# A change to a kernel

A Trainium2 kernel in raw Bass. Each change is traced through the code before it is run; then its result is given, and at the end why.

## The inputs

From the reference program:

~~~python
kernel_name = 'mk_adj_resnorm_d4_adj_r2_218b69'
~~~

The reference program's inputs, by name, type and shape:

~~~text
x: float32 [64, 128, 128]
adj: int32 [64, 128, 128]
nodemask: float32 [64, 128]
L0_gnn_W: float32 [128, 128]
L0_gnn_a: float32 [256, 1]
L1_gnn_Wq: float32 [128, 128]
L1_gnn_Wk: float32 [128, 128]
L1_gnn_Wv: float32 [128, 128]
L1_gnn_ln1_w: float32 [128]
L1_gnn_ln1_b: float32 [128]
L1_gnn_W1: float32 [128, 128]
L1_gnn_b1: float32 [128]
L1_gnn_ln2_w: float32 [128]
L1_gnn_ln2_b: float32 [128]
L1_gnn_W2: float32 [128, 128]
L1_gnn_b2: float32 [128]
L1_gnn_lnf_w: float32 [128]
L1_gnn_lnf_b: float32 [128]
L2_gnn_W_fwd: float32 [128, 128]
L2_gnn_W_bwd: float32 [128, 128]
L2_gnn_W_loop: float32 [128, 128]
L2_gnn_Wg_fwd: float32 [128, 128]
L2_gnn_Wg_bwd: float32 [128, 128]
L2_gnn_Wg_loop: float32 [128, 128]
L2_gnn_b_fwd: float32 [39, 128]
L2_gnn_b_bwd: float32 [39, 128]
L2_gnn_b_loop: float32 [1, 128]
L2_gnn_bg_fwd: float32 [39, 128]
L2_gnn_bg_bwd: float32 [39, 128]
L2_gnn_bg_loop: float32 [1, 128]
L3_gnn_W: float32 [128, 128]
L3_gnn_b: float32 [128]
L3_gnn_a: float32 [4, 64]
~~~

## The kernel

This version passes the check below. Parts that the changes do not touch are left out, as marked.

~~~python
from contextlib import ExitStack
import numpy as np
import concourse.bass as bass
from concourse import mybir
P = 128
GRAPHS = 64
PER_GROUP = 4
CHAINS = 4
GROUPS = GRAPHS // PER_GROUP
ROUNDS = GROUPS // CHAINS
PAIRS = CHAINS // 2
TURNS = GROUPS // 4 - 1
PITCH = 9
FIRST_PACE = 1.0
W = PER_GROUP * P
HEADS = 4
HEAD_C = P // HEADS
HS = HEAD_C + 1
ALPHA = 0.2
# ... lines 20 to 24 left out
I32 = mybir.dt.int32
ALU = mybir.AluOpType
ACT = mybir.ActivationFunctionType
AX_X = mybir.AxisListType.X
WEIGHTS = ["W0", "W0T", "Wq", "Wk", "WvT", "W1T", "W2T", "Wl", "WlT", "WgT", "W3", "W3T"]
# ... lines 30 to 52 stand in the diff
        vec["b_s1"][p] = -1.0 if p else 0.0
        vec["b_s2"][p] = -1.0 if p == 2 else 0.0
    return c
def split_vectors():
    s = np.zeros((P, 4), np.float32)
    for p in range(P):
        slot = p % 32
# ... lines 60 to 62 left out
        if slot < 24:
            part = (slot % 12) // HEADS
# ... lines 65 to 71 stand in the diff
        def chain_tiles(name, shape, dt=F32):
            return [sb(f"{name}{c}", shape, dt) for c in range(CHAINS)]
        def sem(name):
            return ctx.enter_context(nc.semaphore(name))
        bank_a = [ctx.enter_context(nc.psum_tensor(f"bank_a{c}", [P, W], F32)) for c in range(CHAINS)]
        bank_b = [ctx.enter_context(nc.psum_tensor(f"bank_b{c}", [P, W], F32)) for c in range(CHAINS)]
# ... lines 78 to 80 left out
        cst = sb("cst", [P, CONSTS])
# ... lines 82 to 88 left out
        slots0 = sb("slots0", [P, PER_GROUP, P])
        slots3 = sb("slots3", [P, PER_GROUP, P])
        kz3 = sb("kz3", [P, 1])
        ln_b_wide = sb("ln_b_wide", [P, 2, P])
        bias_f = sb("bias_f", [P, BIASES, P])
        bias_h = sb("bias_h", [P, BIASES, P], BF16)
        bias_r = sb("bias_r", [P, BIASES, P])
# ... lines 96 to 106 stand in the diff
        def col(name):
            k = COLUMNS.index(name)
            return cols[:, k:k + 1]
# ... lines 110 to 116 stand in the diff
        x0 = chain_tiles("x0", [P, PER_GROUP, P])
        adj = chain_tiles("adj", [P, PER_GROUP, P], I32)
        x1 = chain_tiles("x1", [P, PER_GROUP, P])
        x2 = chain_tiles("x2", [P, PER_GROUP, P])
        x3 = chain_tiles("x3", [P, PER_GROUP, P])
        xo = chain_tiles("xo", [P, PER_GROUP, P])
        xb = chain_tiles("xb", [P, PER_GROUP, P])
        xT = chain_tiles("xT", [P, PER_GROUP, P])
        val = chain_tiles("val", [P, PER_GROUP, P])
        qT = chain_tiles("qT", [P, PER_GROUP, P])
        sc = chain_tiles("sc", [P, PER_GROUP, P])
        pr = chain_tiles("pr", [P, PER_GROUP, P])
        pT = chain_tiles("pT", [P, PER_GROUP, P])
        t1 = chain_tiles("t1", [P, PER_GROUP, P])
        t2 = chain_tiles("t2", [P, PER_GROUP, P])
        h3 = chain_tiles("h3", [P, PER_GROUP, HEADS, HS])
        pos_m1 = chain_tiles("pos_m1", [P, PER_GROUP, P], BF16)
# ... lines 134 to 141 left out
        e_lhs = chain_tiles("e_lhs", [P, P], BF16)
        e_row = chain_tiles("e_row", [P, P], BF16)
# ... lines 144 to 149 stand in the diff
        def per_graph(tile):
            return tile[:, :].unsqueeze(2).broadcast_to([P, PER_GROUP, P])
# ... lines 152 to 155 left out
        def bank(banks, c):
            return banks[c][:, :].rearrange("p (g k) -> p g k", g=PER_GROUP)
# ... lines 158 to 178 stand in the diff
        class Turn:
            def __init__(self, eng, q, k):
                self.eng, self.q, self.k = eng, q, k
                self.chains = (0, 1) if k % 2 == 0 else (2, 3)
                self.known = {}
            def times(self, factor, plus):
                if isinstance(self.q, int):
                    return factor * (2 * self.q + self.k) + plus
                if (factor, plus) not in self.known:
                    self.known[factor, plus] = self.eng.snap(self.q * (2 * factor) + (factor * self.k + plus))
                return self.known[factor, plus]
            def group(self, c):
                return self.times(2, c % 2 + 1)
            def pair(self):
# ... lines 193 to 198 stand in the diff
                if "load" not in self.known:
                    self.known["load"] = self.eng.to_reg(self.q * 16 + 16 * (self.k // 2 + 1))
                return self.known["load"]
        def side_by_side(first, second):
            due = [next(first, None), next(second, None)]
            halves = (first, second)
# ... lines 205 to 212 stand in the diff
            side_by_side(first(Turn(eng, TURNS, 1)), second(Turn(eng, TURNS, 0)))
            side_by_side(iter(()), second(Turn(eng, TURNS, 1)))
# ... lines 215 to 217 left out
        def _(sp):
            for dst, src in ((cst, const_d), (wts, w_d), (cols, col_d), (spl, split_d), (rows, row_d)):
                sp.dma_start(dst[:], src).then_inc(params_loaded, 16)
# ... lines 221 to 226 stand in the diff
                    sp.wait_ge(params_loaded, 16 * 5)
                    sp.wait_ge(S["l0_res"], done[c])
                    sp.wait_ge(S["masks"], done[c])
                    at = bass.ds(r * (CHAINS * PER_GROUP) + (CHAINS + c) * PER_GROUP, PER_GROUP)
                    sp.dma_start(x0[c][:], x_d[:, at, :]).then_inc(x_loaded[c], 16)
                    sp.dma_start(adj[c][:], adj_d[:, at, :]).then_inc(adj_loaded[c], 16)
        @block.vector
        def _(dve):
            steps = [0]
            def prep(ins):
                steps[0] += 1
                ins.then_inc(S["prep_step"], 1)
                dve.wait_ge(S["prep_step"], steps[0])
# ... lines 240 to 242 left out
            prep(v.memset(a3s[:], 0.0))
# ... lines 244 to 250 stand in the diff
                prep(v.tensor_copy(a0s[:, part:part + 1], col("a0_src")))
# ... lines 252 to 257 left out
            prep(v.tensor_copy(ln_b_wide[:, 0, :], col("ln1_b").broadcast_to([P, P])))
# ... lines 259 to 266 stand in the diff
            prep(v.tensor_scalar(qk[:], bank_a[0][:, 0:P], float(P) ** -0.5, None, ALU.mult))
            prep(v.tensor_copy(gate[:], bank_a[0][:, P:2 * P]))
# ... lines 269 to 277 stand in the diff
            prep(v.scalar_tensor_tensor(bias_l[:], bias_h[:], vec("b_s2"), bias_r[:], ALU.mult, ALU.add))
            prep(v.tensor_scalar(bias_parts[:], bias_l[:], vec("b_keep"), None, ALU.mult))
            prepared["all"] = steps[0]
            def every(u, name, after, op):
                for c in u.chains:
                    for s in after:
                        dve.wait_ge(S[s], u.group(c))
                    op(c).then_inc(S[name], 1)
            def split(u, layer, k, at, src, dst):
                yield at
                every(u, f"{layer}_eh", [f"{layer}_ef"], lambda c: v.tensor_copy(e_h[c][:], e_f[c][:]))
                yield at + 1
                every(u, f"{layer}_er", [f"{layer}_eh"], lambda c: v.scalar_tensor_tensor(
                    e_r[c][:], e_h[c][:], spl[:, k:k + 1], e_f[c][:], ALU.mult, ALU.add))
                yield at + 2
                every(u, f"{layer}_eh2", [f"{layer}_er"], lambda c: v.tensor_copy(e_h2[c][:], e_r[c][:]))
                yield at + 3
                every(u, f"{layer}_parts", [f"{layer}_eh2"], lambda c: v.scalar_tensor_tensor(
                    e_parts[c][:], e_h2[c][:], spl[:, k + 1:k + 2], e_r[c][:], ALU.mult, ALU.add))
                yield at + 4
                every(u, f"{layer}_row", [f"{layer}_parts"], lambda c: v.tensor_scalar(
                    e_row[c][:], e_parts[c][:], vec(dst), vec(src), ALU.mult, ALU.add))
                every(u, f"{layer}_lhs", [f"{layer}_parts"], lambda c: v.tensor_scalar(
                    e_lhs[c][:], e_parts[c][:], vec(src), vec(dst), ALU.mult, ALU.add))
# ... lines 302 to 321 left out
            def first(u):
                yield 0
                for c in u.chains:
                    dve.wait_ge(adj_loaded[c], u.load())
                    v.tensor_scalar(pos_m1[c][:], adj[c][:], 0.0, -1.0, ALU.is_gt, ALU.add).then_inc(S["pos_mask"], 1)
                yield 3
                for c in u.chains:
                    v.tensor_scalar(zero_m[c][:], adj[c][:], 0.0, -1.0, ALU.is_equal, ALU.mult)
                    v.tensor_scalar(one_half[c][:], adj[c][:], 1.0, 0.5, ALU.is_equal, ALU.mult)
                    v.tensor_scalar(one_m1[c][:], adj[c][:], 1.0, -1.0, ALU.is_equal, ALU.add).then_inc(S["masks"], 1)
                yield from split(u, "l0", 0, 4, "src0", "dst0")
                yield 12
                every(u, "l0_leaky", ["l0_relu"], lambda c: v.tensor_tensor(sc[c][:], bank(bank_a, c), sc[c][:], ALU.add))
# ... lines 335 to 341 stand in the diff
                yield from layer_norm(u, "na", "l0_res", 24, lambda c: t2[c], lambda c: x1[c])
# ... lines 343 to 349 stand in the diff
                yield from layer_norm(u, "nb", "l1_gated", 41, lambda c: t1[c], lambda c: t2[c], 4 * EPS)
                yield 49
                every(u, "n1_gated", ["n1_th"], lambda c: v.scalar_tensor_tensor(
                    t2[c][:], t1[c][:], 1.0, bank(bank_b, c), ALU.add, ALU.mult))
# ... lines 354 to 366 stand in the diff
                    at = 22 + PITCH * g
                    yield at
                    for c in u.chains:
                        dve.wait_ge(S["h_relu"], u.head_tile(g, c))
                        v.tensor_tensor(sc[c][:], bank(bank_a, c), sc[c][:], ALU.add).then_inc(S["h_leaky"], 1)
                    yield at + 1
                    for c in u.chains:
                        dve.wait_ge(S["h_leaky"], u.head_tile(g, c))
                        v.tensor_reduce(nmax[c][:], sc[c][:], AX_X, ALU.max, negate=True).then_inc(S["h_max"], 1)
                    heads = {c: bank_b[c][:, 0:HEADS * HS].rearrange("p (h k) -> p h k", h=HEADS) for c in u.chains}
                    yield at + 7
                    for c in u.chains:
                        dve.wait_ge(S["h_pv"], u.head_tile(g, c))
                        v.reciprocal(rsum[c][:].unsqueeze(2), heads[c][:, :, HEAD_C:HS]).then_inc(S["h_rs"], 1)
                    yield at + 8
                    for c in u.chains:
                        dve.wait_ge(S["h_rs"], u.head_tile(g, c))
# ... lines 384 to 390 stand in the diff
            pool.wait_ge(S["prep_pow"], 1)
            pool.wait_ge(S["prep_step"], prepared["all"])
            row_wide = [P, PER_GROUP, P]
            def add_to(u, name, after, dst, a, b, op=ALU.add):
                for c in u.chains:
                    pool.wait_ge(S[after], u.group(c))
                    nc.gpsimd.tensor_tensor(dst[c][:], a(c), b(c), op).then_inc(S[name], 1)
            def spread(u, layer, selector):
                add_to(u, f"{layer}_rhs", f"{layer}_row", e_rhs,
                       lambda c: e_row[c][:].unsqueeze(1).broadcast_to([P, 4, P]), lambda c: selector[:], ALU.mult)
            def rstd_of(u, norm):
                k = u.chains[0] // 2
                pool.wait_ge(S[norm + "_veps"], u.pair())
# ... lines 404 to 413 stand in the diff
                rstd_of(u, "na")
                yield 30
                add_to(u, "xb_ready", "na_x", xb, lambda c: x1[c][:], lambda c: row("lnf_b").unsqueeze(1).broadcast_to(row_wide))
                yield 43
                rstd_of(u, "nb")
                yield 52
                rstd_of(u, "nc")
                yield 59
                rstd_of(u, "nd")
                yield 61
                add_to(u, "n3_w", "nd_x", t1, lambda c: t1[c][:], lambda c: row("lnf_w").unsqueeze(1).broadcast_to(row_wide), ALU.mult)
                yield 62
                add_to(u, "l1_res", "n3_w", t2, lambda c: t1[c][:], lambda c: xb[c][:])
                yield 65
                rstd_of(u, "ne")
            def second(u):
                yield 9
# ... lines 431 to 441 stand in the diff
                    nc.gpsimd.tensor_tensor(t1[c][:], t1[c][:], x3[c][:], ALU.add).then_inc(S["l3_res"], 1)
# ... lines 443 to 445 left out
                for c in u.chains:
                    pool.wait_ge(stored[c], u.load())
            run(pool, first, second)
        @block.scalar
        def _(act):
            act.wait_ge(S["prep_step"], prepared["all"])
            def move(u, name, after, dst, src, func=ACT.Copy, **kw):
                for c in u.chains:
                    act.wait_ge(S[after], u.group(c))
                    nc.scalar.activation(dst(c), src(c), func, **kw).then_inc(S[name], 1)
            def a_bank(c):
# ... lines 457 to 465 stand in the diff
                    last.then_inc(S[layer + "_h"], 1)
            def first(u):
                yield 2
                move(u, "l0_xT", "l0_xTp", lambda c: xT[c][:], a_bank)
                yield 3
                move(u, "l0_ef", "l0_ep", lambda c: e_f[c][:], lambda c: bank_a[c][:, 0:P])
                yield 4
# ... lines 473 to 480 stand in the diff
                weigh(u, "l0")
                yield 21
                move(u, "l0_act", "l0_h", lambda c: t2[c][:], lambda c: t1[c][:], ACT.Exp, bias=-1.0)
                yield 29
                move(u, "l1_xT", "l1_xTp", lambda c: xT[c][:], a_bank)
                yield 30
                move(u, "l1_qT", "l1_qTp", lambda c: qT[c][:], b_bank)
# ... lines 488 to 499 stand in the diff
                weigh(u, "l1")
                yield 39
                move(u, "l1_act", "l1_h", lambda c: t2[c][:], lambda c: t1[c][:], ACT.Tanh, scale=0.5)
                yield 46
                move(u, "n1_xT", "n1_xTp", lambda c: xT[c][:], a_bank)
                yield 48
# ... lines 506 to 516 stand in the diff
                move(u, "l3_ef", "l3_ep", lambda c: e_f[c][:], lambda c: bank_a[c][:, 0:P], ACT.Identity, bias=kz3[:, 0:1])
                yield 15
                move(u, "l3_h", "l3_hp", lambda c: h3[c][:, :, :, 0:HEAD_C],
                     lambda c: bank_b[c][:, :].rearrange("p (g h k) -> p g h k", g=PER_GROUP, h=HEADS))
                for g in range(PER_GROUP):
                    at = 22 + PITCH * g
                    yield at - 1
                    for c in u.chains:
                        act.wait_ge(S["h_z"], u.head_tile(g, c))
# ... lines 526 to 533 stand in the diff
                        nc.scalar.activation(pT[c][:], a_bank(c), ACT.Copy).then_inc(S["h_pT"], 1)
# ... lines 535 to 545 stand in the diff
            t = nc.tensor
            pe.wait_ge(params_loaded, 16 * 5)
            pe.wait_ge(S["prep_step"], prepared["operands"])
# ... lines 549 to 557 left out
            def cut(banks, c, g):
                return banks[c][:, g * P:(g + 1) * P]
# ... lines 560 to 566 left out
            def project(u, name, after, banks, weights, bias=None):
                for c in u.chains:
# ... lines 569 to 573 left out
                    for g in range(PER_GROUP):
                        last = t.matmul(cut(banks, c, g), xT[c][:, g, :], weights, start=bias is None and g == 0,
                                        stop=g == PER_GROUP - 1, skip_group_check=True)
                    last.then_inc(S[name], 1)
            def logits(u, name, after, slots):
                for c in u.chains:
                    for s in after:
                        pe.wait_ge(S[s], u.group(c))
                    for g in range(PER_GROUP):
                        last = t.matmul(bank_a[c][:, 0:P], slots[:, g, :], xT[c][:, g, :], start=g == 0, stop=g == PER_GROUP - 1)
                    last.then_inc(S[name], 1)
            def attend(u, layer):
                for c in u.chains:
# ... lines 587 to 595 stand in the diff
                for c in u.chains:
                    pe.wait_ge(x_loaded[c], u.load())
                    for g in range(PER_GROUP):
                        last = t.transpose(cut(bank_a, c, g), x0[c][:, g, :], ident)
                    last.then_inc(S["l0_xTp"], 1)
                yield 2
                logits(u, "l0_ep", ["l0_xT"], slots0)
                yield 3
# ... lines 604 to 613 stand in the diff
                attend(u, "l0")
                yield 28
                transposes(u, "l1_xTp", ["na_x", "l0_rs"], x1)
                yield 29
                for c in u.chains:
                    pe.wait_ge(S["l1_xT"], u.group(c))
                    pe.wait_ge(S["l0_h"], u.group(c))
                    t.matmul(bank_b[c][:, :], qk[:], flat(xT[c]), start=True, stop=True).then_inc(S["l1_qTp"], 1)
# ... lines 622 to 637 left out
                project(u, "n1_hp", ["n1_xT", "l1_h"], bank_b, w1a[:], bias=0)
                yield 54
# ... lines 640 to 651 stand in the diff
                    for g in range(PER_GROUP):
                        last = t.matmul(cut(bank_b, c, g), one_half[c][:, g, :], t2[c][:, g, :], start=True, stop=True)
                    last.then_inc(S["l2_out"], 1)
# ... lines 655 to 659 left out
                for g in range(PER_GROUP):
                    at = 22 + PITCH * g
# ... lines 662 to 672 left out
                    for c in u.chains:
                        pe.wait_ge(S["h_exp"], u.head_tile(g, c))
                        for h in range(HEADS):
                            last = t.transpose(cut(bank_a, c, h), pr[c][:, h, :], ident)
                        last.then_inc(S["h_pTp"], 1)
                    yield at + 6
                    for c in u.chains:
                        pe.wait_ge(S["h_pT"], u.head_tile(g, c))
                        if g == 0:
                            pe.wait_ge(S["l3_h"], u.group(c))
                        else:
                            pe.wait_ge(S["h_out"], u.head_tile(g - 1, c))
                        for h in range(HEADS):
                            last = t.matmul(bank_b[c][:, h * HS:(h + 1) * HS], pT[c][:, h, :], h3[c][:, g, h, :], start=True, stop=True)
# ... lines 687 to 693 stand in the diff
    def f(name):
        return np.asarray(inputs[name])
    arrays = {
# ... lines 697 to 706 left out
        "rows_in": np.ascontiguousarray(np.broadcast_to(np.stack([
            f("L1_gnn_b1"), f("L1_gnn_b2"), f("L2_gnn_b_loop")[0], f("L2_gnn_bg_loop")[0], f("L3_gnn_b"),
# ... lines 709 to 714 stand in the diff
    out = nc.dram_tensor("out", (P, GRAPHS, P), F32, kind="ExternalOutput").ap()
# ... lines 716 to 718 left out
~~~

## The check

Each version is built for the chip and then run in the instruction-level simulator with its race detector on. The run must end, and the outputs must be finite and agree with the reference within bounds. A version can fail by a data race, a semaphore race, a deadlock, NaN or inf, wrong values, a read of memory that it has not written, or a refusal by the build. The simulator fills memory that was never written with NaN and refuses most reads of bytes that still belong to an earlier tile.

## Change 1, to the kernel above

~~~diff
--- before.py
+++ after.py
@@ -30,23 +30,25 @@
 COLUMNS = ["a0_src", "a0_dst", "ln1_w", "ln1_b", "ln2_w", "ln2_b", "a3_src", "a3_dst", "b3"]
 ROWS = ["b1", "b2", "b_loop", "bg_loop", "b3", "lnf_w", "lnf_b"]
 VECTORS = ["s1", "s2", "src0", "dst0", "src3", "dst3", "b_s1", "b_s2", "b_keep"]
-CONSTS = P + HEADS + 2 * W + len(VECTORS)
+CONSTS = P + HEADS + W + len(VECTORS)
 BIASES = 5
+FIRST_REL = 2
+RELS = 39
+SCAN = PER_GROUP
+SCANS = GRAPHS // SCAN
 def constants():
     c = np.zeros((P, CONSTS), np.float32)
     c[:, :P] = np.eye(P)
     for h in range(HEADS):
         c[h * HEAD_C:(h + 1) * HEAD_C, P + h] = 1
-    sel0 = c[:, P + HEADS:P + HEADS + W].reshape(P, PER_GROUP, P)
-    sel3 = c[:, P + HEADS + W:P + HEADS + 2 * W].reshape(P, HEADS, P)
-    vec = {name: c[:, P + HEADS + 2 * W + k] for k, name in enumerate(VECTORS)}
+    sel3 = c[:, P + HEADS:P + HEADS + W].reshape(P, HEADS, P)
+    vec = {name: c[:, P + HEADS + W + k] for k, name in enumerate(VECTORS)}
     for p in range(P):
-        g, slot = divmod(p, 32)
+        slot = p % 32
         if slot < 24:
             sel3[p, slot % HEADS] = 1
             vec["src3" if slot < 12 else "dst3"][p] = 1
         if slot < 6:
-            sel0[p, g] = 1
             vec["src0" if slot < 3 else "dst0"][p] = 1
     for p in range(3):
         vec["b_keep"][p] = 1
@@ -65,7 +67,7 @@
             s[p, 2] = -1.0 if part else 0.0
             s[p, 3] = -1.0 if part == 2 else 0.0
     return s
-def graph_layers_kernel(nc, x_d, adj_d, w_d, col_d, row_d, const_d, split_d, out_d):
+def graph_layers_kernel(nc, x_d, adj_d, w_d, col_d, row_d, const_d, split_d, rel_w_d, rel_b_d, out_d):
     with ExitStack() as ctx:
         def sb(name, shape, dt=F32):
             return ctx.enter_context(nc.sbuf_tensor(name, shape, dt))
@@ -96,11 +98,17 @@
         bias_l = sb("bias_l", [P, BIASES, P])
         bias_parts = sb("bias_parts", [P, BIASES, P], BF16)
         ones_h = sb("ones_h", [P, P], BF16)
-        ones_col = sb("ones_col", [P, 1])
         big_gat = sb("big_gat", [P, P], BF16)
         big_att = sb("big_att", [P, P], BF16)
-        sel0 = sb("sel0", [P, PER_GROUP, P], BF16)
         sel3 = sb("sel3", [P, HEADS, P], BF16)
+        rel_w = sb("rel_w", [P, 4, P])
+        rel_b = sb("rel_b", [P, 4, P])
+        scan = [sb(f"scan{k}", [P, SCAN, P], I32) for k in range(2)]
+        rel_id = sb("rel_id", [P, 1])
+        scan_max = sb("scan_max", [P, SCANS])
+        any_max = sb("any_max", [P, 1])
+        top = sb("top", [1, 1])
+        flag = sb("flag", [1, 1], I32)
         half_pow = sb("half_pow", [P, 2 * PER_GROUP])
         def wt(name):
             return wts[:, WEIGHTS.index(name), :]
@@ -110,7 +118,7 @@
         def row(name):
             return rows[:, ROWS.index(name), :]
         def vec(name):
-            k = P + HEADS + 2 * W + VECTORS.index(name)
+            k = P + HEADS + W + VECTORS.index(name)
             return cst[:, k:k + 1]
         ident = cst[:, 0:P]
         head_of = cst[:, P:P + HEADS]
@@ -144,6 +152,7 @@
         e_rhs = chain_tiles("e_rhs", [P, 4, P], BF16)
         nmax = chain_tiles("nmax", [P, PER_GROUP])
         rsum = chain_tiles("rsum", [P, PER_GROUP])
+        rowsum = chain_tiles("rowsum", [P, PER_GROUP])
         stats = [sb(f"stats{k}", [P, 2, 2, 2, 3]) for k in range(PAIRS)]
         veps = [sb(f"veps{k}", [P, 2 * PER_GROUP]) for k in range(PAIRS)]
         rstd = [sb(f"rstd{k}", [P, 2, PER_GROUP]) for k in range(PAIRS)]
@@ -158,21 +167,28 @@
         def flat(tile):
             return tile[:].rearrange("p a k -> p (a k)")
         params_loaded = sem("params_loaded")
+        rel_w_loaded = sem("rel_w_loaded")
+        scan_loaded = [sem(f"scan_loaded{k}") for k in range(2)]
+        rel_adj_loaded = sem("rel_adj_loaded")
+        rel_b_loaded = sem("rel_b_loaded")
         x_loaded = [sem(f"x_loaded{c}") for c in range(CHAINS)]
         adj_loaded = [sem(f"adj_loaded{c}") for c in range(CHAINS)]
         stored = [sem(f"stored{c}") for c in range(CHAINS)]
-        names = """n1_gated h_z h_relu l0_relu prep_step prep_pe prep_pow
+        names = """n1_gated h_z h_relu l0_relu l0_leaky prep_step prep_pe prep_pow
             pos_mask masks
             l0_xTp l0_xT l0_ep l0_valp l0_val l0_ef l0_z
-            l1_xTp l1_xT l1_qTp l1_qT l1_sp l1_valp l1_val l1_shift
-            n1_xTp n1_xT n1_hp n1_th n2_xTp n2_xT n2_hp xb_ready n3_scaled n3_w
+            l1_xTp l1_xT l1_qTp l1_qT l1_sp l1_valp l1_val
+            n1_xTp n1_xT n1_hp n1_th n2_xTp n2_xT n2_hp xb_ready n3_w
             l2_xTp l2_xT l2_hp l2_gp l2_th l2_v l2_out l2_res
-            l3_xTp l3_xT l3_ep l3_hp l3_h l3_ef l3_out l3_res
-            h_leaky h_max h_sub h_exp h_pTp h_pT h_pv h_rs h_out""".split()
+            l3_xTp l3_xT l3_ep l3_hp l3_h l3_ef l3_res
+            h_leaky h_max h_exp h_pTp h_pT h_pv h_rs h_out""".split()
+        names += """scan_step scan_row flag_set
+            rel_adjTp rel_adjT rel_hTp rel_hT rel_gp rel_g rel_zero
+            rel_id_set rel_u rel_th rel_a rel_v rel_mm rel_out rel_extra rel_added""".split()
         for layer in ("l0", "l3"):
             names += [f"{layer}_{s}" for s in ("eh", "er", "eh2", "parts", "lhs", "row", "rhs")]
         for layer in ("l0", "l1"):
-            names += [f"{layer}_{s}" for s in ("leaky", "max", "sub", "exp", "pTp", "pT", "pv", "rs", "h", "act", "gated", "res")]
+            names += [f"{layer}_{s}" for s in ("max", "exp", "pTp", "pT", "pv", "rs", "h", "act", "gated", "res")]
         for norm in ("na", "nb", "nc", "nd", "ne", "nf", "ng"):
             names += [f"{norm}_{s}" for s in ("stats", "veps", "rstd", "x")]
         S = {name: sem(name) for name in names}
@@ -193,6 +209,17 @@
                 return self.times(1, 1)
             def head_tile(self, g, c):
                 return self.times(2 * PER_GROUP, 2 * g + c % 2 + 1)
+            def nth(self, c, per_group, k, step=None):
+                at = self.times(2 * per_group, (c % 2) * per_group + k + 1)
+                return at if step is None else self.eng.to_reg(step + at)
+            def graphs(self, c):
+                if isinstance(self.q, int):
+                    at = (2 * (2 * self.q + self.k) + c % 2) * PER_GROUP
+                    return slice(at, at + PER_GROUP)
+                return bass.ds(self.q * (4 * PER_GROUP) + (2 * self.k + c % 2) * PER_GROUP, PER_GROUP)
+            def loads(self, c, per_group, step=None):
+                at = self.times(32 * per_group, 16 * (c % 2) * per_group + 16)
+                return at if step is None else self.eng.to_reg(step * 16 + at)
             def load(self):
                 if isinstance(self.q, int):
                     return 16 * (self.q + self.k // 2 + 1)
@@ -205,8 +232,12 @@
             while due[0] is not None or due[1] is not None:
                 k = 0 if due[1] is None or (due[0] is not None and due[0] * FIRST_PACE <= due[1]) else 1
                 due[k] = next(halves[k], None)
-        def run(eng, first, second):
-            side_by_side(first(Turn(eng, 0, 0)), iter(()))
+        other_rels = {}
+        def run(eng, first, second, look=iter(())):
+            side_by_side(first(Turn(eng, 0, 0)), look)
+            if eng is not nc.gpsimd:
+                eng.wait_ge(S["flag_set"], 1)
+                other_rels[eng] = eng.value_load(flag[0:1, 0:1], min_val=0, max_val=1)
             with eng.Fori(0, TURNS) as q:
                 side_by_side(first(Turn(eng, q, 1)), second(Turn(eng, q, 0)))
                 side_by_side(first(Turn(eng, q, 2)), second(Turn(eng, q, 1)))
@@ -221,6 +252,11 @@
             for c in range(CHAINS):
                 sp.dma_start(x0[c][:], x_d[:, c * PER_GROUP:(c + 1) * PER_GROUP, :]).then_inc(x_loaded[c], 16)
                 sp.dma_start(adj[c][:], adj_d[:, c * PER_GROUP:(c + 1) * PER_GROUP, :]).then_inc(adj_loaded[c], 16)
+            sp.dma_start(rel_w[:], rel_w_d).then_inc(rel_w_loaded, 16)
+            for k in range(SCANS):
+                if k >= 2:
+                    sp.wait_ge(S["scan_step"], k - 1)
+                sp.dma_start(scan[k % 2][:], adj_d[:, k * SCAN:(k + 1) * SCAN, :]).then_inc(scan_loaded[k % 2], 16)
             with sp.Fori(0, ROUNDS - 1) as r:
                 done = [sp.to_reg(r * CHAINS + (c + 1)) for c in range(CHAINS)]
                 for c in range(CHAINS):
@@ -244,7 +280,6 @@
             prep(v.memset(slots0[:], 0.0))
             prep(v.memset(slots3[:], 0.0))
             prep(v.memset(ones_h[:], 1.0))
-            prep(v.memset(ones_col[:], 1.0))
             for c in range(CHAINS):
                 prep(v.memset(h3[c][:, :, :, HEAD_C:HS], 1.0))
             for part in range(3):
@@ -259,8 +294,7 @@
             prep(v.tensor_copy(ln_b_wide[:, 1, :], col("ln2_b").broadcast_to([P, P])))
             prep(v.tensor_scalar(big_gat[:], ident, NEG_GAT, None, ALU.mult))
             prep(v.tensor_scalar(big_att[:], ident, NEG_ATT, None, ALU.mult))
-            prep(v.tensor_copy(sel0[:], cst[:, P + HEADS:P + HEADS + W].rearrange("p (a k) -> p a k", a=4)))
-            prep(v.tensor_copy(sel3[:], cst[:, P + HEADS + W:P + HEADS + 2 * W].rearrange("p (a k) -> p a k", a=4)))
+            prep(v.tensor_copy(sel3[:], cst[:, P + HEADS:P + HEADS + W].rearrange("p (a k) -> p a k", a=4)))
             prep(v.tensor_copy(bias_f[:, 2:5, :], rows[:, 2:5, :]))
             prepared["operands"] = steps[0]
             dve.wait_ge(S["prep_pe"], 1)
@@ -269,9 +303,9 @@
             for k, b in enumerate(("b1", "b2")):
                 prep(v.tensor_tensor(bias_f[:, k, :], bank_a[0][:, (2 + k) * P:(3 + k) * P], row(b), ALU.add))
             for g in range(PER_GROUP):
-                prep(v.tensor_copy(slots0[:, g, 32 * g:32 * g + 32], bank_b[0][:, 0:32]))
-                prep(v.tensor_copy(slots3[:, g, 32 * g:32 * g + 32], bank_b[0][:, 32:64]))
-            prep(v.tensor_copy(kz3[:], bank_b[0][:, 64:65]))
+                prep(v.tensor_scalar(slots0[:, g, 32 * g:32 * g + 32], bank_b[0][:, 0:32], ALPHA, None, ALU.mult))
+                prep(v.tensor_scalar(slots3[:, g, 32 * g:32 * g + 32], bank_b[0][:, 32:64], ALPHA, None, ALU.mult))
+            prep(v.tensor_scalar(kz3[:], bank_b[0][:, 64:65], ALPHA, None, ALU.mult))
             prep(v.tensor_copy(bias_h[:], bias_f[:]))
             prep(v.scalar_tensor_tensor(bias_r[:], bias_h[:], vec("b_s1"), bias_f[:], ALU.mult, ALU.add))
             prep(v.tensor_copy(bias_h[:], bias_r[:]))
@@ -335,7 +369,7 @@
                 yield 13
                 every(u, "l0_max", ["l0_leaky"], lambda c: v.tensor_reduce(nmax[c][:], sc[c][:], AX_X, ALU.max, negate=True))
                 yield 19
-                every(u, "l0_rs", ["l0_pv"], lambda c: v.reciprocal(rsum[c][:], bank_a[c][:, 0:PER_GROUP]))
+                every(u, "l0_rs", ["l0_exp"], lambda c: v.reciprocal(rsum[c][:], rowsum[c][:]))
                 yield 22
                 every(u, "l0_gated", ["l0_act"], lambda c: v.scalar_tensor_tensor(
                     t2[c][:], t2[c][:], 1.0, t1[c][:], ALU.min, ALU.max))
@@ -343,7 +377,7 @@
                 yield 32
                 every(u, "l1_max", ["l1_sp"], lambda c: v.tensor_reduce(nmax[c][:], bank(bank_a, c), AX_X, ALU.max, negate=True))
                 yield 37
-                every(u, "l1_rs", ["l1_pv"], lambda c: v.reciprocal(rsum[c][:], bank_a[c][:, 0:PER_GROUP]))
+                every(u, "l1_rs", ["l1_exp"], lambda c: v.reciprocal(rsum[c][:], rowsum[c][:]))
                 yield 40
                 every(u, "l1_gated", ["l1_act"], lambda c: v.scalar_tensor_tensor(
                     t1[c][:], t2[c][:], 1.0, t1[c][:], ALU.add, ALU.mult))
@@ -354,13 +388,70 @@
                 yield from layer_norm(u, "nc", "n1_gated", 50, lambda c: t2[c], lambda c: t1[c], 4 * EPS)
                 yield from layer_norm(u, "nd", "n2_hp", 57, lambda c: bank(bank_b, c), lambda c: t1[c])
                 yield from layer_norm(u, "ne", "l1_res", 63, lambda c: t2[c], lambda c: x2[c])
+            def look():
+                for k in range(SCANS):
+                    yield 2 * k + 5
+                    dve.wait_ge(scan_loaded[k % 2], 16 * (k // 2 + 1))
+                    v.tensor_reduce(scan_max[:, k:k + 1], scan[k % 2][:].rearrange("p a k -> p (a k)"), AX_X,
+                                    ALU.max).then_inc(S["scan_step"], 1)
+                yield 38
+                dve.wait_ge(S["scan_step"], SCANS)
+                v.tensor_reduce(any_max[:], scan_max[:], AX_X, ALU.max).then_inc(S["scan_step"], 1)
+                yield 44
+                dve.wait_ge(S["scan_row"], 1)
+                v.tensor_reduce(top[:], bank_a[2][0:1, 0:P], AX_X, ALU.max).then_inc(S["scan_step"], 1)
+                dve.wait_ge(S["scan_step"], SCANS + 2)
+                v.tensor_scalar(flag[:], top[:], float(FIRST_REL - 1), None, ALU.is_gt).then_inc(S["flag_set"], 1)
+            def relations(u, c):
+                adj_r = scan[0][:]
+                dve.wait_ge(rel_adj_loaded, u.loads(c, 1))
+                v.tensor_copy(xb[c][:], adj_r)
+                v.memset(x3[c][:], 0.0).then_inc(S["rel_zero"], 1)
+                dve.wait_ge(S["rel_zero"], u.group(c))
+                v.memset(rel_id[:], float(FIRST_REL)).then_inc(S["rel_id_set"], 1)
+                with dve.Fori(0, RELS) as r:
+                    id_set = u.nth(c, RELS + 1, 0, r)
+                    used, done = ([u.nth(c, times, d, r * 2) for d in range(2)] for times in (2 * RELS + 1, 2 * RELS))
+                    loaded = u.loads(c, RELS, r)
+                    dve.wait_ge(S["rel_id_set"], id_set)
+                    dve.wait_ge(rel_b_loaded, loaded)
+                    dve.wait_ge(S["rel_g"], u.nth(c, 2, 1))
+                    dve.wait_ge(S["rel_adjT"], u.group(c))
+                    for d, (h, g, a) in enumerate(((val, qT, x1), (sc, pr, None))):
+                        def wide(k):
+                            return rel_b[:, 2 * d + k, :].unsqueeze(1).broadcast_to([P, PER_GROUP, P])
+                        if d == 1:
+                            dve.wait_ge(S["rel_v"], done[0])
+                        v.tensor_tensor(t1[c][:], g[c][:], wide(1), ALU.add).then_inc(S["rel_u"], 1)
+                        dve.wait_ge(S["rel_mm"], used[d])
+                        v.tensor_tensor(pT[c][:], h[c][:], wide(0), ALU.add).then_inc(S["rel_a"], 1)
+                        v.tensor_scalar(xb[c][:], a[c][:] if a else adj_r, rel_id[:, 0:1], 0.5, ALU.is_equal, ALU.mult)
+                        dve.wait_ge(S["rel_a"], done[d])
+                        dve.wait_ge(S["rel_th"], done[d])
+                        v.scalar_tensor_tensor(pT[c][:], t1[c][:], 1.0, pT[c][:], ALU.add, ALU.mult).then_inc(S["rel_v"], 1)
+                    dve.wait_ge(S["rel_v"], done[1])
+                    v.tensor_scalar(rel_id[:], rel_id[:], 1.0, None, ALU.add).then_inc(S["rel_id_set"], 1)
             def second(u):
                 yield 4
                 every(u, "l2_v", ["l2_th", "l2_hp"], lambda c: v.scalar_tensor_tensor(
                     t2[c][:], t1[c][:], 1.0, bank(bank_b, c), ALU.add, ALU.mult))
+                yield 4.5
+                with dve.If(other_rels[dve] > 0):
+                    for c in u.chains:
+                        relations(u, c)
                 yield 6
-                every(u, "l2_res", ["l2_out"], lambda c: v.scalar_tensor_tensor(
-                    t1[c][:], bank(bank_b, c), 0.0, x2[c][:], ALU.max, ALU.add))
+                def residual():
+                    every(u, "l2_res", ["l2_out"], lambda c: v.scalar_tensor_tensor(
+                        t1[c][:], bank(bank_b, c), 0.0, x2[c][:], ALU.max, ALU.add))
+                with dve.If(other_rels[dve] > 0):
+                    for c in u.chains:
+                        dve.wait_ge(S["l2_out"], u.group(c))
+                        dve.wait_ge(S["rel_extra"], u.group(c))
+                        v.tensor_tensor(bank(bank_b, c), bank(bank_b, c), x3[c][:], ALU.add).then_inc(S["rel_added"], 1)
+                    dve.wait_ge(S["rel_added"], u.group(u.chains[1]))
+                    residual()
+                with dve.Else():
+                    residual()
                 yield from layer_norm(u, "nf", "l2_res", 7, lambda c: t1[c], lambda c: x3[c])
                 yield from split(u, "l3", 2, 14, "src3", "dst3")
                 for g in range(PER_GROUP):
@@ -384,7 +475,7 @@
                         v.tensor_tensor(t1[c][:, g, :].rearrange("p (h k) -> p h k", h=HEADS), heads[c][:, :, 0:HEAD_C],
                                         rsum[c][:].unsqueeze(2).broadcast_to([P, HEADS, HEAD_C]), ALU.mult).then_inc(S["h_out"], 1)
                 yield from layer_norm(u, "ng", "l3_res", 22 + PITCH * 3 + 10, lambda c: t1[c], lambda c: xo[c])
-            run(dve, first, second)
+            run(dve, first, second, look())
         @block.gpsimd
         def _(pool):
             nc.gpsimd.memset(half_pow[:], -0.5).then_inc(S["prep_pow"], 1)
@@ -404,10 +495,6 @@
                 nc.gpsimd.tensor_tensor(rstd[k][:].rearrange("p a g -> p (a g)"), veps[k][:], half_pow[:],
                                         ALU.pow).then_inc(S[norm + "_rstd"], 1)
             def first(u):
-                yield 9
-                spread(u, "l0", sel0)
-                yield 14
-                add_to(u, "l0_sub", "l0_max", sc, lambda c: sc[c][:], lambda c: per_graph(nmax[c]))
                 yield 23
                 add_to(u, "l0_res", "l0_gated", t2, lambda c: t2[c][:], lambda c: x0[c][:])
                 yield 26
@@ -431,11 +518,6 @@
                 rstd_of(u, "nf")
                 yield 19
                 spread(u, "l3", sel3)
-                for g in range(PER_GROUP):
-                    yield 22 + PITCH * g + 2
-                    for c in u.chains:
-                        pool.wait_ge(S["h_max"], u.head_tile(g, c))
-                        nc.gpsimd.tensor_tensor(sc[c][:], sc[c][:], per_graph(nmax[c]), ALU.add).then_inc(S["h_sub"], 1)
                 yield 22 + PITCH * 3 + 9
                 for c in u.chains:
                     pool.wait_ge(S["h_out"], u.head_tile(PER_GROUP - 1, c))
@@ -457,9 +539,17 @@
                 return bank(bank_a, c)
             def b_bank(c):
                 return bank(bank_b, c)
+            def soften(u, layer, src):
+                for c in u.chains:
+                    act.wait_ge(S[layer + "_max"], u.group(c))
+                    for g in range(PER_GROUP):
+                        last = nc.scalar.activation(pr[c][:, g, :], src(c)[:, g, :], ACT.Exp, bias=nmax[c][:, g:g + 1],
+                                                    accum_out=rowsum[c][:, g:g + 1])
+                    last.then_inc(S[layer + "_exp"], 1)
             def weigh(u, layer):
                 for c in u.chains:
                     act.wait_ge(S[layer + "_rs"], u.group(c))
+                    act.wait_ge(S[layer + "_pv"], u.group(c))
                     for g in range(PER_GROUP):
                         last = nc.scalar.activation(t1[c][:, g, :], bank_b[c][:, g * P:(g + 1) * P], ACT.Copy,
                                                     scale=rsum[c][:, g:g + 1])
@@ -473,8 +563,8 @@
                 move(u, "l0_val", "l0_valp", lambda c: val[c][:], b_bank, ACT.Identity, bias=1.0)
                 yield 11
                 move(u, "l0_relu", "l0_z", lambda c: sc[c][:], a_bank, ACT.Relu, scale=1 / ALPHA - 1)
-                yield 15
-                move(u, "l0_exp", "l0_sub", lambda c: pr[c][:], lambda c: sc[c][:], ACT.Exp, scale=ALPHA)
+                yield 14
+                soften(u, "l0", lambda c: sc[c])
                 yield 17
                 move(u, "l0_pT", "l0_pTp", lambda c: pT[c][:], a_bank)
                 yield 20
@@ -488,12 +578,7 @@
                 yield 32
                 move(u, "l1_val", "l1_valp", lambda c: val[c][:], b_bank)
                 yield 33
-                for c in u.chains:
-                    act.wait_ge(S["l1_max"], u.group(c))
-                    for g in range(PER_GROUP):
-                        last = nc.scalar.activation(pr[c][:, g, :], bank_a[c][:, g * P:(g + 1) * P], ACT.Exp,
-                                                    bias=nmax[c][:, g:g + 1])
-                    last.then_inc(S["l1_exp"], 1)
+                soften(u, "l1", a_bank)
                 yield 35
                 move(u, "l1_pT", "l1_pTp", lambda c: pT[c][:], a_bank)
                 yield 38
@@ -506,11 +591,35 @@
                 move(u, "n1_th", "n1_hp", lambda c: t1[c][:], b_bank, ACT.Tanh, scale=0.5)
                 yield 55
                 move(u, "n2_xT", "n2_xTp", lambda c: xT[c][:], a_bank)
+            def relations(u, c):
+                act.wait_ge(S["l2_v"], u.group(c))
+                act.dma_start(scan[0][:], adj_d[:, u.graphs(c), :]).then_inc(rel_adj_loaded, 16)
+                act.wait_ge(S["rel_adjTp"], u.group(c))
+                nc.scalar.activation(x1[c][:], a_bank(c), ACT.Copy).then_inc(S["rel_adjT"], 1)
+                for d, (h, g) in enumerate(((val, qT), (sc, pr))):
+                    act.wait_ge(S["rel_hTp"], u.nth(c, 2, d))
+                    nc.scalar.activation(pT[c][:], a_bank(c), ACT.Copy).then_inc(S["rel_hT"], 1)
+                    act.wait_ge(S["rel_gp"], u.nth(c, 2, d))
+                    nc.scalar.activation(h[c][:], b_bank(c), ACT.Copy)
+                    nc.scalar.activation(g[c][:], a_bank(c), ACT.Copy).then_inc(S["rel_g"], 1)
+                with act.Fori(0, RELS) as r:
+                    done = [u.nth(c, 2 * RELS, d, r * 2) for d in range(2)]
+                    act.wait_ge(S["rel_id_set"], u.nth(c, RELS + 1, 0, r))
+                    act.dma_start(rel_b[:].rearrange("p a k -> p (a k)"), rel_b_d[bass.ds(r, 1), :].broadcast_to([P, 4 * P])).then_inc(rel_b_loaded, 16)
+                    for d in range(2):
+                        act.wait_ge(S["rel_u"], done[d])
+                        nc.scalar.activation(t1[c][:], t1[c][:], ACT.Tanh, scale=0.5).then_inc(S["rel_th"], 1)
+                act.wait_ge(S["rel_out"], u.group(c))
+                nc.scalar.activation(x3[c][:], a_bank(c), ACT.Copy).then_inc(S["rel_extra"], 1)
             def second(u):
                 yield 1
                 move(u, "l2_xT", "l2_xTp", lambda c: xT[c][:], a_bank)
                 yield 3
                 move(u, "l2_th", "l2_gp", lambda c: t1[c][:], a_bank, ACT.Tanh, scale=0.5)
+                yield 4.5
+                with act.If(other_rels[act] > 0):
+                    for c in u.chains:
+                        relations(u, c)
                 yield 12
                 move(u, "l3_xT", "l3_xTp", lambda c: xT[c][:], a_bank)
                 yield 14
@@ -526,8 +635,10 @@
                         nc.scalar.activation(sc[c][:], a_bank(c), ACT.Relu, scale=1 / ALPHA - 1).then_inc(S["h_relu"], 1)
                     yield at + 3
                     for c in u.chains:
-                        act.wait_ge(S["h_sub"], u.head_tile(g, c))
-                        nc.scalar.activation(pr[c][:], sc[c][:], ACT.Exp, scale=ALPHA).then_inc(S["h_exp"], 1)
+                        act.wait_ge(S["h_max"], u.head_tile(g, c))
+                        for h in range(HEADS):
+                            last = nc.scalar.activation(pr[c][:, h, :], sc[c][:, h, :], ACT.Exp, bias=nmax[c][:, h:h + 1])
+                        last.then_inc(S["h_exp"], 1)
                     yield at + 5
                     for c in u.chains:
                         act.wait_ge(S["h_pTp"], u.head_tile(g, c))
@@ -535,11 +646,7 @@
                 yield 22 + PITCH * 3 + 14
                 for c in u.chains:
                     act.wait_ge(S["ng_x"], u.group(c))
-                    if isinstance(u.q, int):
-                        at = slice((2 * (2 * u.q + u.k) + c % 2) * PER_GROUP, (2 * (2 * u.q + u.k) + c % 2 + 1) * PER_GROUP)
-                    else:
-                        at = bass.ds(u.q * (4 * PER_GROUP) + (2 * u.k + c % 2) * PER_GROUP, PER_GROUP)
-                    act.dma_start(out_d[:, at, :], xo[c][:]).then_inc(stored[c], 16)
+                    act.dma_start(out_d[:, u.graphs(c), :], xo[c][:]).then_inc(stored[c], 16)
             run(act, first, second)
         @block.tensor
         def _(pe):
@@ -587,9 +694,7 @@
                     pe.wait_ge(S[layer + "_pT"], u.group(c))
                     pe.wait_ge(S[layer + "_val"], u.group(c))
                     for g in range(PER_GROUP):
-                        t.matmul(cut(bank_b, c, g), pT[c][:, g, :], val[c][:, g, :], start=True, stop=True)
-                    for g in range(PER_GROUP):
-                        last = t.matmul(bank_a[c][:, g:g + 1], pT[c][:, g, :], ones_col[:], start=True, stop=True)
+                        last = t.matmul(cut(bank_b, c, g), pT[c][:, g, :], val[c][:, g, :], start=True, stop=True)
                     last.then_inc(S[layer + "_pv"], 1)
             def first(u):
                 yield 1
@@ -604,10 +709,14 @@
                 project(u, "l0_valp", [], bank_b, wt("W0"))
                 yield 10
                 for c in u.chains:
-                    for s in ("l0_rhs", "l0_lhs", "pos_mask"):
+                    for s in ("l0_lhs", "pos_mask"):
                         pe.wait_ge(S[s], u.group(c))
-                    t.matmul(bank_a[c][:, :], e_lhs[c][:], flat(e_rhs[c]), start=True, stop=False)
-                    t.matmul(bank_a[c][:, :], big_gat[:], flat(pos_m1[c]), start=False, stop=True).then_inc(S["l0_z"], 1)
+                    t.matmul(bank_a[c][:, :], big_gat[:], flat(pos_m1[c]), start=True, stop=False, skip_group_check=True)
+                    for g in range(PER_GROUP):
+                        quad = slice(32 * g, 32 * g + 32)
+                        last = t.matmul(cut(bank_a, c, g), e_lhs[c][quad, :], e_row[c][quad, :], start=False,
+                                        stop=g == PER_GROUP - 1, skip_group_check=True)
+                    last.then_inc(S["l0_z"], 1)
                 yield 16
                 transposes(u, "l0_pTp", ["l0_exp"], pr)
                 yield 18
@@ -640,12 +749,50 @@
                 transposes(u, "n2_xTp", ["nc_x"], t1)
                 yield 56
                 project(u, "n2_hp", ["n2_xT", "n1_gated"], bank_b, w2a[:], bias=1)
+            def look():
+                yield 41
+                pe.wait_ge(S["scan_step"], SCANS + 1)
+                t.transpose(bank_a[2][0:1, 0:P], any_max[:], ident).then_inc(S["scan_row"], 1)
+            def relations(u, c):
+                pe.wait_ge(rel_w_loaded, 16)
+                pe.wait_ge(S["l2_v"], u.group(c))
+                pe.wait_ge(S["rel_zero"], u.group(c))
+                for g in range(PER_GROUP):
+                    last = t.transpose(cut(bank_a, c, g), xb[c][:, g, :], ident)
+                last.then_inc(S["rel_adjTp"], 1)
+                for d in range(2):
+                    if d == 0:
+                        pe.wait_ge(S["rel_adjT"], u.group(c))
+                    else:
+                        pe.wait_ge(S["rel_g"], u.nth(c, 2, 0))
+                    t.matmul(bank_a[c][:, :], rel_w[:, 2 * d, :], flat(xT[c]), start=True, stop=True).then_inc(S["rel_hTp"], 1)
+                    for g in range(PER_GROUP):
+                        t.matmul(cut(bank_b, c, g), xT[c][:, g, :], rel_w[:, 2 * d, :], start=True, stop=True)
+                    pe.wait_ge(S["rel_hT"], u.nth(c, 2, d))
+                    for g in range(PER_GROUP):
+                        last = t.matmul(cut(bank_a, c, g), pT[c][:, g, :], rel_w[:, 2 * d + 1, :], start=True, stop=True)
+                    last.then_inc(S["rel_gp"], 1)
+                pe.wait_ge(S["rel_g"], u.nth(c, 2, 1))
+                pe.wait_ge(S["rel_zero"], u.group(c))
+                t.matmul(bank_a[c][:, :], ident, flat(x3[c]), start=True, stop=False, skip_group_check=True).then_inc(S["rel_mm"], 1)
+                with pe.Fori(0, RELS) as r:
+                    done = [u.nth(c, 2 * RELS, d, r * 2) for d in range(2)]
+                    for d in range(2):
+                        pe.wait_ge(S["rel_v"], done[d])
+                        for g in range(PER_GROUP):
+                            last = t.matmul(cut(bank_a, c, g), xb[c][:, g, :], pT[c][:, g, :], start=False, stop=False, skip_group_check=True)
+                        last.then_inc(S["rel_mm"], 1)
+                t.matmul(bank_a[c][:, :], ident, flat(x3[c]), start=False, stop=True, skip_group_check=True).then_inc(S["rel_out"], 1)
             def second(u):
                 yield 0
                 transposes(u, "l2_xTp", ["ne_x"], x2)
                 yield 2
                 project(u, "l2_gp", ["l2_xT"], bank_a, gate[:], bias=3)
                 project(u, "l2_hp", ["nd_x"], bank_b, wt("WlT"), bias=2)
+                yield 4.5
+                with pe.If(other_rels[pe] > 0):
+                    for c in u.chains:
+                        relations(u, c)
                 yield 5
                 for c in u.chains:
                     pe.wait_ge(S["l2_v"], u.group(c))
@@ -687,7 +834,7 @@
                         last.then_inc(S["h_pv"], 1)
                 yield 22 + PITCH * 3 + 9
                 pe.wait_ge(S["h_out"], u.head_tile(PER_GROUP - 1, u.chains[1]))
-            run(pe, first, second)
+            run(pe, first, second, look())
 def kernel(**inputs):
     import concourse.bacc as bacc
     from concourse.bass_utils import run_bass_kernel_spmd
@@ -709,6 +856,10 @@
             f("L1_gnn_lnf_w"), f("L1_gnn_lnf_b")])[None], (P, len(ROWS), P))),
         "consts_in": constants(),
         "split_in": split_vectors(),
+        "rel_weights_in": np.ascontiguousarray(np.stack([
+            f("L2_gnn_W_fwd").T, f("L2_gnn_Wg_fwd").T, f("L2_gnn_W_bwd").T, f("L2_gnn_Wg_bwd").T], axis=1)),
+        "rel_biases_in": np.ascontiguousarray(np.concatenate([
+            f("L2_gnn_b_fwd"), f("L2_gnn_bg_fwd"), f("L2_gnn_b_bwd"), f("L2_gnn_bg_bwd")], axis=1)),
     }
     nc = bacc.Bacc("TRN2", target_bir_lowering=False, num_devices=1)
     args = [nc.dram_tensor(name, a.shape, mybir.dt.from_np(a.dtype), kind="ExternalInput").ap() for name, a in arrays.items()]
~~~

### Trace

1. Hunks in order.
- Constants: `sel0` leaves `cst`, `CONSTS` shrinks by W, `vec` offset moves; `SCAN` = 4, `SCANS` = 16, `RELS` = 39.
- Signature gains `rel_w_d`, `rel_b_d`; the host adds two arrays.
- SBUF: `ones_col`, `sel0` go; `rel_w`, `rel_b`, `scan[0..1]`, `rel_id`, `scan_max`, `any_max`, `top`, `flag`, `rowsum` come.
- Semaphores: scan and rel names added; `*_sub`, `l1_shift`, `n3_scaled`, `l3_out`, `l1_leaky` removed.
- `Turn.nth`, `graphs`, `loads`; `run` interleaves `look` and loads `flag` into a register.
- SP: `rel_w` load, 16 scan loads of `adj_d`.
- DVE: `slots0`, `slots3`, `kz3` scaled by ALPHA; reciprocals read `rowsum`; `look`, `relations`, `If`/`Else` on `l2_res`.
- Pool: `spread` of l0, `l0_sub`, `h_sub` removed.
- ACT: `soften` with `accum_out`; `weigh` waits on `_pv`; `relations`; per-head Exp; store through `graphs`.
- PE: `attend` loses the `ones_col` matmuls; `l0_z` becomes four 32-row matmuls; `look` transposes into `bank_a[2]`; `relations`.

2. Constants. `sel3` sits at `P + HEADS : P + HEADS + W` in the host array and in the DVE copy; `vec` starts at `P + HEADS + W` on both sides, and `CONSTS` ends after the nine vectors. The offsets agree.

3. SBUF. Added per partition: `rel_w` 2048, `rel_b` 2048, `scan` 2 × 2048, `rowsum` 64, small tiles under 100 bytes; `sel0` frees 1024 and `cst` 2048. Net growth is about 5 KiB. Lines 82 to 88 and 134 to 141 are left out, so the total cannot be formed.

4. Removed semaphore names. `l0_sub` had the Pool producer and the ACT waiter `l0_exp`; both go. `h_sub` likewise. `l0_rhs` stays in `names` and its PE wait is dropped together with `spread(u, "l0", sel0)`. No printed line waits on a count that nobody raises.

5. Arithmetic of the ALPHA move. Before: `Exp(ALPHA * (z + relu(4z) - max))`. After: logits carry ALPHA, and `sc = z' + relu(4z')` with `bias=nmax`; leaky is positively homogeneous, so the unmasked terms match. The mask `big_gat` is no longer scaled by 0.2 and only grows in effect. `rowsum[c][:, g]` from `accum_out` replaces the ones matmul, and `l0_rs` reads it behind `l0_exp`. Values hold.

6. Scan, by hand. k = 0, 1: loads with no wait. k = 2 writes `scan[0]` after `scan_step >= 1`, the reduce of k = 0. k = 15 waits for 14, the reduce of k = 13 in `scan[1]`. DVE waits `16 * (k // 2 + 1)`: 16 at k = 0, 128 at k = 15; one DMA per semaphore is in flight. `any_max` follows `scan_step >= 16` and raises it to 17; PE waits 17, transposes, raises `scan_row`; `top` gives 18 = `SCANS + 2`; `flag_set` follows. Does the interleave deadlock? PE reaches `look` at 41 after its first-half steps up to 41 (ties go to `first`); DVE raises 17 at its position 38, needing only earlier PE steps; DVE waits `scan_row` at 44. No cycle. `bank_a[2]` belongs to chain 2, whose first transpose comes after PE's `flag_set` wait, hence after the `top` read. The chain closes on that wait.

7. `relations` runs only when some `adj` entry exceeds 1; the input values are not given. It is emitted either way. Its counts: `rel_id_set` rises 1 + 39 per group, matching `RELS + 1`; `rel_mm` 1 + 78 matches `2 * RELS + 1`. The `rel_b` reload waits `rel_id_set`, raised after `rel_v >= done[1]`, which follows the last readers of `rel_b`. The counts agree.

8. Removed wait on `l0_rhs`. PE now reads `e_row[c]` directly but waits only on `("l0_lhs", "pos_mask")`. In `split`, `every(u, "l0_row", ...)` is issued for both chains, then `every(u, "l0_lhs", ...)`, both on DVE with no semaphore between them. Formerly the chain was `l0_row` → Pool → `l0_rhs` → PE. Now the write of `e_row[c]` is covered only by the increment of a later DVE instruction. The Trainium skill, "PSUM — Partial Sum Buffer", states that the VectorE queue is strict FIFO; on completion order of two such writes the Trainium skill does not say. The passing code leans on the same shape for `zero_m` under `masks`. This stays a possible race.

9. The new `l0_z` matmuls, by hand. The first, `big_gat` × `flat(pos_m1[c])`, has 128 rows, `start=True`, and writes all 512 columns of `bank_a[c]`, which is `[P, W]` fp32 = 2048 bytes per partition, one bank. Then g = 0 uses partitions 0:32 and writes columns 0:128; g = 1 uses 32:64 and columns 128:256; g = 2 uses 64:96; g = 3 uses 96:128 and columns 384:512. `e_lhs[c][quad, :]` is `[32, 128]`, so every output covers partitions 0 to 127. The written bits are set by the first matmul, so each adds; the sum equals the old `sel0` form. The operands: the Trainium skill, "TensorE: Matmul & The Clock Gate", says the row tile follows the start partition of `lhsT` and `rhs`, at 0/32/64/96, and that matmuls in distinct row groups run concurrently, starting a few ns apart. All four starts are legal, so no printed operand forces a refusal.

10. Are those four writes ordered? They are four row tiles, issued back to back with no `wait_ge` between; only `last` carries `then_inc(S["l0_z"], 1)`. All four write the same bank in all four quadrants. The Trainium skill, "PSUM — Partial Sum Buffer", states that different row tiles may not access one bank at the same time, that software must synchronise them, and that such writes raise the collision error; disjoint columns of a bank do not help. `skip_group_check=True` concerns accumulation groups and adds no ordering. The conflict arises between g = 0 and g = 1 for chain 0 in `first(Turn(eng, 0, 0))` at position 10, whatever the flag.

11. Remaining places. `soften` waits `l0_max`, which follows `l0_leaky` on `sc`. `weigh` now waits both `_rs` and `_pv`, covering `bank_b`. The rewrite of `rowsum` in l1 follows `l1_max`, downstream of `l0_h` and so of `l0_rs`. `graphs(c)` repeats the old store index. The head Exp reads `nmax` behind `h_max`; the next `h_relu` on `sc` waits for the next `h_z`, which PE raises after its own wait on `h_exp`. The PSUM-in-place add that raises `rel_added` has one PSUM tensor input, fp32.

12. Weighing. The row-tile bank conflict of step 10 is certain on every schedule and is met in the first group. The `e_row` ordering of step 8 is possible at the same place and is also a data race. A build refusal over space or registers cannot be shown from the printed lines. The forecast is a PSUM bank conflict in the `l0_z` matmuls.

Verdict before the run: it fails with a data race (chance of passing: 14 in 100).

### Result

The version failed with a data race.

~~~text
PsumBankConflict: PSUM bank conflict (core 0): PE WRITE(bank_a0) and the earlier PE WRITE(bank_a0) both use PSUM bank 0, partitions 0-31, and nothing orders them: the earlier instruction is PE instruction #33 and engine PE is only synchronized with PE instructions through #23. PSUM collision: two Tensor Engine matmuls from different row tiles (stationary operands at SBUF partitions 0 and 32, tiling mode 32x128) write the same PSUM bank quadrant (partitions 0-127 and 0-127) without ordering. The PE array runs different row tiles of one tiling mode concurrently; on trn2 this is NRT error 1004 (PSUM_COLLISION) at 4 or more fp32 columns per matmul and silently wrong sums at 1-2 columns.
Prior Instruction I-3683 :  PE Matmult out=[dt.float32@bank_a0_set:[[512, 128], [1, 128]]] in=[dt.bfloat16@e_row0_set:[[128, 32], [1, 128]], dt.bfloat16@e_lhs0_set:[[128, 32], [1, 128]]] start_tensor_calc=False stop_tensor_calc=False tile_size=(32, 128) tile_position=(0, 0) 
Current Instruction I-3684 :  PE Matmult out=[dt.float32@bank_a0_set+128:[[512, 128], [1, 128]]] in=[dt.bfloat16@e_row0_set+4096:[[128, 32], [1, 128]], dt.bfloat16@e_lhs0_set+4096:[[128, 32], [1, 128]]] start_tensor_calc=False stop_tensor_calc=False tile_size=(32, 128) tile_position=(32, 0) 
~~~

## Trying a fix

Step 10 found this. PE instruction #33 is the g = 0 matmul (I-3683, rows at 0), and I-3684 is g = 1 (rows at 32); both write `bank_a0`, while PE is synchronized only through #23. The repair tried here makes each of the row tiles after the first wait for its predecessor's completion; `l0_rhs`, now idle, gives up its semaphore for that.

~~~diff
--- before.py
+++ after.py
@@ -176,5 +176,5 @@
         stored = [sem(f"stored{c}") for c in range(CHAINS)]
         names = """n1_gated h_z h_relu l0_relu l0_leaky prep_step prep_pe prep_pow
-            pos_mask masks
+            pos_mask masks l0_quad l3_rhs
             l0_xTp l0_xT l0_ep l0_valp l0_val l0_ef l0_z
             l1_xTp l1_xT l1_qTp l1_qT l1_sp l1_valp l1_val
@@ -187,5 +187,5 @@
             rel_id_set rel_u rel_th rel_a rel_v rel_mm rel_out rel_extra rel_added""".split()
         for layer in ("l0", "l3"):
-            names += [f"{layer}_{s}" for s in ("eh", "er", "eh2", "parts", "lhs", "row", "rhs")]
+            names += [f"{layer}_{s}" for s in ("eh", "er", "eh2", "parts", "lhs", "row")]
         for layer in ("l0", "l1"):
             names += [f"{layer}_{s}" for s in ("max", "exp", "pTp", "pT", "pv", "rs", "h", "act", "gated", "res")]
@@ -715,6 +715,10 @@
                     for g in range(PER_GROUP):
                         quad = slice(32 * g, 32 * g + 32)
+                        if g > 0:
+                            pe.wait_ge(S["l0_quad"], u.nth(c, PER_GROUP - 1, g - 1))
                         last = t.matmul(cut(bank_a, c, g), e_lhs[c][quad, :], e_row[c][quad, :], start=False,
                                         stop=g == PER_GROUP - 1, skip_group_check=True)
+                        if g < PER_GROUP - 1:
+                            last.then_inc(S["l0_quad"], 1)
                     last.then_inc(S["l0_z"], 1)
                 yield 16
~~~

`l0_quad` rises three times per chain, six per turn, and `nth(c, 3, g - 1)` gives exactly the predecessor's count; PE raises it before it waits, so no deadlock. The number of semaphores is unchanged. In the loop six more count registers are snapped per turn on PE, each used once, which may strain register space. A second fault may still hide in the scan, in `accum_out` or in the emitted `relations` branch. Chance of passing: 70 in 100.

The patched version passed the check.

The run confirms that a wait on `l0_quad` between neighbouring row tiles ends the conflict, and that the `nth` counts and six extra snaps build; the patched version was not run on a chip. The patch cures the fault. A wait is not the only repair that the rule allows: row tiles that write different banks do not conflict. The patch gives up the overlap of the four row tiles within each chain and keeps the rest of the change. The run does not show whether the `relations` branch was taken.

## Why change 1 failed

The rule is the one that step 10 takes from the Trainium skill, "PSUM — Partial Sum Buffer": different row tiles must not write one bank at the same time, and software has to order them. Before the change both `l0_z` matmuls used all 128 rows, so they belonged to one row tile and needed no wait between them.

A chip would be harmed: the message reports error 1004 at 4 or more fp32 columns per matmul, and these write 128 (not run on a chip).

The trace in hindsight. Steps 9 and 10 decided it, and they hold.

The failing run settles that the build accepted the kernel, which closes the doubt over space in step 3, a total that rested on left-out lines. The possible race of step 8 on `e_row` did not appear: the patched version still waits only on `l0_lhs` and `pos_mask` before it reads `e_row`, and it passed with the race detector on. Step 7 left open whether `relations` runs, since the input values are not printed. The conflict is met before PE's wait on `flag_set`, so before `relations` can be reached; whether `relations` ran in the patched version is not shown.

To carry over. When a change splits a 128-row matmul into slices of `lhsT` and `rhs` that start at partitions 0, 32, 64 and 96, check the bank and quadrants of each output. Different row tiles of one tiling mode whose outputs share a bank and a quadrant must be kept apart or ordered, for example by different banks or by a wait or an explicit drain between them; disjoint columns of one bank are not enough.
